# Spreading the merge pieces over slots 0, 1, 2, 4, 5, 6 of each block, with the statistics and bias tasks in slots 3 and 7

A Trainium2 kernel in raw Bass, reviewed for correctness before it was run.

## The reference

~~~python
import numpy as np
import jax
import jax.numpy as jnp
def _softmax(x, axis=-1):
    return jax.nn.softmax(x, axis=axis)
def _gelu(x):
    return jax.nn.gelu(x, approximate=True)
def _silu(x):
    return jax.nn.silu(x)
def _sigmoid(x):
    return jax.nn.sigmoid(x)
def _layernorm(x, axis=-1, eps=1e-5):
    m = jnp.mean(x, axis=axis, keepdims=True)
    v = jnp.var(x, axis=axis, keepdims=True)
    return (x - m) / jnp.sqrt(v + eps)
def _scatter_add(tgt, idx, src, axis=0):
    return tgt.at[idx].add(src)
def _segment_sum(src, seg, n):
    return jax.ops.segment_sum(src, seg, n)
kernel_name = 'mk_conv_preact_d2_conv_nchw192_2dbabe'
def setup_inputs(seed: int = 0):
    np.random.seed(seed)
    _w = jnp.asarray
    def _rec_inputs():
        import jax
        import jax.numpy as jnp
        _gk = jax.random.key(seed)
        x = -0.0002221 + 1 * jax.random.normal(jax.random.fold_in(_gk, 1), (8, 192, 128, 128), jnp.float32)
        return x
    x = _rec_inputs()
    def _L0_conv_setup():
        import jax, jax.numpy as jnp
        import numpy as np
        B, C, H, W = (8, 192, 128, 128)
        NH, WS, PS = (6, 8, 8)
        HD = C // NH
        SCALE = HD ** (-0.5)
        def _rel_pos_log(ws):
            coords = np.stack(np.meshgrid(np.arange(ws), np.arange(ws), indexing='ij'))
            cf = coords.reshape(2, -1)
            rp = (cf[:, :, None] - cf[:, None, :]).transpose(1, 2, 0).astype(np.float32)
            return jnp.asarray(np.sign(rp) * np.log1p(np.abs(rp)))
        key = jax.random.key(seed)
        ks = jax.random.split(key, 8)
        s = 0.02
        return {'x': jax.random.normal(ks[0], (B, C, H, W), jnp.float32), 'V_w': jax.random.normal(ks[1], (C, C), jnp.float32) * s, 'V_b': jnp.zeros((C,), jnp.float32), 'QK_w': jax.random.normal(ks[2], (2 * C, C), jnp.float32) * s, 'QK_b': jnp.zeros((2 * C,), jnp.float32), 'proj_w': jax.random.normal(ks[3], (C, C), jnp.float32) * s, 'proj_b': jnp.zeros((C,), jnp.float32), 'meta_w1': jax.random.normal(ks[4], (2, 256), jnp.float32) * s, 'meta_b1': jnp.zeros((256,), jnp.float32), 'meta_w2': jax.random.normal(ks[5], (256, NH), jnp.float32) * s, 'meta_b2': jnp.zeros((NH,), jnp.float32)}
    _L0_conv_all = _L0_conv_setup()
    _L0_conv_in = {k: v for k, v in _L0_conv_all.items() if k in ('V_w', 'V_b', 'QK_w', 'QK_b', 'proj_w', 'proj_b', 'meta_w1', 'meta_b1', 'meta_w2', 'meta_b2', )}
    del _L0_conv_all
    def _L1_conv_setup():
        import jax, jax.numpy as jnp
        from jax import lax
        import numpy as np
        B, C, H, W = (16, 192, 128, 128)
        key = jax.random.key(seed)
        k1, k2, k3 = jax.random.split(key, 3)
        x = jax.random.normal(k1, (B, C, H, W), dtype=jnp.float32)
        fan_in = C
        bound = 1.0 / np.sqrt(fan_in)
        merge_w = jax.random.uniform(k2, (C, C, 1, 1), dtype=jnp.float32, minval=-bound, maxval=bound)
        merge_b = jax.random.uniform(k3, (C,), dtype=jnp.float32, minval=-bound, maxval=bound)
        return {'x': x, 'merge_w': merge_w, 'merge_b': merge_b}
    _L1_conv_all = _L1_conv_setup()
    _L1_conv_in = {k: v for k, v in _L1_conv_all.items() if k in ('merge_w', 'merge_b', )}
    del _L1_conv_all
    return {
        "x": x,
        "L0_conv_V_w": _L0_conv_in["V_w"],
        "L0_conv_V_b": _L0_conv_in["V_b"],
        "L0_conv_QK_w": _L0_conv_in["QK_w"],
        "L0_conv_QK_b": _L0_conv_in["QK_b"],
        "L0_conv_proj_w": _L0_conv_in["proj_w"],
        "L0_conv_proj_b": _L0_conv_in["proj_b"],
        "L0_conv_meta_w1": _L0_conv_in["meta_w1"],
        "L0_conv_meta_b1": _L0_conv_in["meta_b1"],
        "L0_conv_meta_w2": _L0_conv_in["meta_w2"],
        "L0_conv_meta_b2": _L0_conv_in["meta_b2"],
        "L1_conv_merge_w": _L1_conv_in["merge_w"],
        "L1_conv_merge_b": _L1_conv_in["merge_b"],
    }
def reference(x, L0_conv_V_w, L0_conv_V_b, L0_conv_QK_w, L0_conv_QK_b, L0_conv_proj_w, L0_conv_proj_b, L0_conv_meta_w1, L0_conv_meta_b1, L0_conv_meta_w2, L0_conv_meta_b2, L1_conv_merge_w, L1_conv_merge_b):
    import jax
    import jax.numpy as jnp
    def _L0_conv_ref(x, V_w, V_b, QK_w, QK_b, proj_w, proj_b, meta_w1, meta_b1, meta_w2, meta_b2):
        import jax, jax.numpy as jnp
        import numpy as np
        B, C, H, W = (8, 192, 128, 128)
        NH, WS, PS = (6, 8, 8)
        HD = C // NH
        SCALE = HD ** (-0.5)
        def _rel_pos_log(ws):
            coords = np.stack(np.meshgrid(np.arange(ws), np.arange(ws), indexing='ij'))
            cf = coords.reshape(2, -1)
            rp = (cf[:, :, None] - cf[:, None, :]).transpose(1, 2, 0).astype(np.float32)
            return jnp.asarray(np.sign(rp) * np.log1p(np.abs(rp)))
        N = WS * WS
        v = jnp.einsum('bchw,oc->bohw', x, V_w) + V_b[None, :, None, None]
        qk = jnp.einsum('bchw,oc->bohw', x, QK_w) + QK_b[None, :, None, None]
        qkv = jnp.concatenate([qk, v], axis=1)
        t = qkv.transpose(0, 2, 3, 1).reshape(B, H // WS, WS, W // WS, WS, 3 * C)
        wins = t.transpose(0, 1, 3, 2, 4, 5).reshape(-1, N, 3 * C)
        B_ = wins.shape[0]
        qkv3 = wins.reshape(B_, N, 3, NH, HD).transpose(2, 0, 3, 1, 4)
        q, k, vv = (qkv3[0] * SCALE, qkv3[1], qkv3[2])
        cg = N // (PS * PS)
        qp = q.reshape(B_, NH, cg, PS, PS, HD).transpose(0, 1, 2, 5, 3, 4)
        kp = k.reshape(B_, NH, cg, PS, PS, HD).transpose(0, 1, 2, 5, 3, 4)
        o = jnp.fft.irfft2(jnp.fft.rfft2(qp) * jnp.fft.rfft2(kp), s=(PS, PS))
        o = o.transpose(0, 1, 2, 4, 5, 3).reshape(B_, NH, N, HD)
        rp = _rel_pos_log(WS)
        bias = jax.nn.relu(rp @ meta_w1 + meta_b1) @ meta_w2 + meta_b2
        bias = bias.transpose(2, 0, 1)
        attn = jnp.einsum('bhnd,bhmd->bhnm', o, vv) + bias[None]
        attn = jax.nn.softmax(attn, axis=-1)
        y = jnp.einsum('bhnm,bhmd->bhnd', attn, vv).transpose(0, 2, 1, 3).reshape(B_, N, C)
        y = y.reshape(B, H // WS, W // WS, WS, WS, C).transpose(0, 1, 3, 2, 4, 5).reshape(B, H, W, C)
        y = y.transpose(0, 3, 1, 2)
        return jnp.einsum('bchw,oc->bohw', y, proj_w) + proj_b[None, :, None, None]
    def _L1_conv_ref(x, merge_w, merge_b):
        import jax, jax.numpy as jnp
        from jax import lax
        import numpy as np
        B, C, H, W = (16, 192, 128, 128)
        c = x.shape[1]
        dn = lax.conv_dimension_numbers(x.shape, (c, 1, 3, 3), ('NCHW', 'OIHW', 'NCHW'))
        lap = jnp.array([[0.0, -1.0, 0.0], [-1.0, 4.0, -1.0], [0.0, -1.0, 0.0]], dtype=x.dtype)
        lap_k = jnp.broadcast_to(lap.reshape(1, 1, 3, 3), (c, 1, 3, 3))
        edges = lax.conv_general_dilated(x, lap_k, window_strides=(1, 1), padding=((1, 1), (1, 1)), dimension_numbers=dn, feature_group_count=c)
        out = x + edges
        dn1 = lax.conv_dimension_numbers(out.shape, merge_w.shape, ('NCHW', 'OIHW', 'NCHW'))
        y = lax.conv_general_dilated(out, merge_w, window_strides=(1, 1), padding='VALID', dimension_numbers=dn1)
        return y + merge_b[None, :, None, None]
    def _gn(v, G=32, eps=1e-5):
        B_, C_, H_, W_ = v.shape
        g = v.reshape(B_, G, C_ // G, H_, W_)
        m = jnp.mean(g, axis=(2, 3, 4), keepdims=True)
        s = jnp.var(g, axis=(2, 3, 4), keepdims=True)
        return ((g - m) / jnp.sqrt(s + eps)).reshape(v.shape)
    def _ln_c(v, eps=1e-6):
        m = jnp.mean(v, axis=1, keepdims=True)
        s = jnp.var(v, axis=1, keepdims=True)
        return (v - m) / jnp.sqrt(s + eps)
    def _ln_t(v, eps=1e-5):
        m = jnp.mean(v, axis=-1, keepdims=True)
        s = jnp.var(v, axis=-1, keepdims=True)
        return (v - m) / jnp.sqrt(s + eps)
    def _to_tokens(v):
        B_, C_, H_, W_ = v.shape
        return v.reshape(B_, C_, H_ * W_).transpose(0, 2, 1)
    def _from_tokens(t, like):
        B_, C_, H_, W_ = like.shape
        return t.transpose(0, 2, 1).reshape(B_, C_, H_, W_)
    x = x + _L0_conv_ref(_gn(x), L0_conv_V_w, L0_conv_V_b, L0_conv_QK_w, L0_conv_QK_b, L0_conv_proj_w, L0_conv_proj_b, L0_conv_meta_w1, L0_conv_meta_b1, L0_conv_meta_w2, L0_conv_meta_b2)
    x = x + _L1_conv_ref(_gn(x), L1_conv_merge_w, L1_conv_merge_b)
    return x
_drawn_inputs = setup_inputs
def setup_inputs(seed=0):
    import zlib
    import numpy as np
    out = dict(_drawn_inputs(seed))
    spreads = {'L0_conv_V_b': (0.0, 0.798),
     'L0_conv_QK_b': (0.0, 0.8),
     'L0_conv_proj_b': (0.0, 0.341),
     'L0_conv_meta_b1': (0.0, 2.0),
     'L0_conv_meta_b2': (0.0, 2.0)}
    factors = {'L0_conv_V_w': 8.0,
     'L0_conv_QK_w': 8.0,
     'L0_conv_proj_w': 4.933,
     'L0_conv_meta_w1': 22.067,
     'L0_conv_meta_w2': 8.0,
     'L1_conv_merge_b': 4.473}
    for name, (base, spread) in spreads.items():
        noise = np.random.default_rng([zlib.crc32(name.encode()), seed]).standard_normal(out[name].shape)
        drawn = base * np.exp(spread * noise) if base else spread * noise
        out[name] = jnp.asarray(drawn.astype(out[name].dtype))
    for name, factor in factors.items():
        out[name] = (out[name] * factor).astype(out[name].dtype)
    return out
~~~

## The kernel before

This version passed the check below.

Parts that the change does not touch are left out, as marked.

~~~python
from contextlib import ExitStack
import numpy as np
import concourse.bass as bass
from concourse import mybir
F32 = mybir.dt.float32
F32R = mybir.dt.float32r
ALU = mybir.AluOpType
ACT = mybir.ActivationFunctionType
AX = mybir.AxisListType
C = 192
CA, CB = 128, 64
NH, HD, WS = 6, 32, 8
N = WS * WS
QK, QKV = 2 * C, 3 * C
G, CG, GP = 32, 6, 4
EPS = 1e-5
NF = 94
HID = 256
STAT = 512
LOAD = 1024
NLOAD = 3
BIAS_ROWS = (64, 96)
PIECES = 6
STENCIL_LAG, MERGE_LAG = 18, 19
def fourier():
    n = np.arange(WS)
    rows, cols = np.meshgrid(n, n, indexing="ij")
    forward, inverse = [], []
    scale = HD ** -0.5 / N
    for u in range(WS):
        for v in range(WS):
            if (-u % WS, -v % WS) < (u, v):
                continue
            theta = (2 * np.pi / WS * ((u * rows + v * cols) % WS)).ravel()
            c, s = np.cos(theta), np.sin(theta)
            if (-u % WS, -v % WS) == (u, v):
                forward.append(np.round(c))
                inverse.append(scale * np.round(c))
            else:
                forward += [c, -s, c - s]
                inverse += [2 * scale * (c + s), 2 * scale * (s - c), -2 * scale * s]
    return np.array(forward).T, np.array(inverse)
def constants():
    forward, inverse = fourier()
    coords = np.stack(np.meshgrid(np.arange(WS), np.arange(WS), indexing="ij")).reshape(2, -1)
    rp = (coords[:, :, None] - coords[:, None, :]).astype(np.float32)
    rp = np.sign(rp) * np.log1p(np.abs(rp))
    channel, part = np.arange(C), np.arange(G * GP)
    twice = np.concatenate([channel, channel[CA:]])
    return {
        "fwd": np.tile(forward, (2, 1)),
        "inv": inverse,
        "rp": rp.transpose(0, 2, 1).reshape(2, N * N),
        "ident": np.eye(128),
        "part_mates": (part[:, None] // GP == part[None] // GP) / GP,
        "part_spread": (part[:, None] // GP == twice[None] // CG) / GP,
        "mates": (channel[:, None] // CG == twice[None] // CG) / CG,
    }
def merge_blocks(weight):
    t = weight.T
    aa, ab, ba, bb = t[:CA, :CA], t[:CA, CA:], t[CA:, :CA], t[CA:, CA:]
    none_a, none_b, none_s = np.zeros((CA, CB)), np.zeros((CB, CA)), np.zeros((CB, CB))
    from_a = np.concatenate([aa, ab, none_a, none_a, ab], axis=1)
    from_b = np.concatenate([np.concatenate([ba, none_b]), np.concatenate([none_b, ba]),
                             np.block([[bb, none_s], [none_s, bb]])], axis=1)
    return np.stack([from_a, from_b])
def proj_blocks(weight):
    t = weight.T
    aa, ab, ba, bb = t[:CA, :CA], t[:CA, CA:], t[CA:, :CA], t[CA:, CA:]
    none, square, wide = np.zeros((CA, CB)), np.zeros((CB, CB)), np.zeros((CB, CA))
    corner = np.concatenate([bb, square], axis=1)
    return np.concatenate([aa, np.concatenate([ba, wide]), np.concatenate([wide, ba]),
                           np.concatenate([ab, none], axis=1),
                           np.concatenate([corner, wide]), np.concatenate([wide, corner])], axis=1)
def program(nc, x, out, w):
    B, _, H, W = x.shape
    assert W == 128 and H == 128
    NP = H * W // 128
    SPAIRS = W // 16
    SD = SPAIRS // 2
    NS = H // WS
    PAIRS, STRIPS = B * NP, B * NS
    DOUBLES = PAIRS // 2
    PW = W + 2
    GS = CG * H * W // GP
    NL = GS // LOAD
    PER = LOAD // STAT
    BLOCKS = STRIPS + MERGE_LAG
    x1_dram = nc.dram_tensor("x1_dram", x.shape, F32, kind="Internal").ap()
    with ExitStack() as ctx:
        def sb(name, shape, dtype=F32):
            return ctx.enter_context(nc.sbuf_tensor(name, shape, dtype))
        def ps(name, banks):
            return ctx.enter_context(nc.psum_tensor(name, [128, 512 * banks], F32))
        def sem(name):
            return ctx.enter_context(nc.semaphore(name))
# ... lines 97 to 122 left out
        SA, SB = 10 * PW, 6 * PW
# ... lines 124 to 133 left out
        at += 3072
        x1s = late[:, at:at + 4 * WS * W].rearrange("p (t k n) -> p t k n", t=2, k=2)
        rp, hid = late[0:2, 0:N * N], late[:, N * N:3 * N * N].rearrange("p (t n) -> p t n", t=2)
        at = 3 * N * N
        mb1, mw2 = late[:, at:at + 2], late[:, at + 2:at + 2 + 2 * NH].rearrange("p (t h) -> p t h", t=2)
        mw1, mb2 = late[0:2, at + 16:at + 16 + HID], late[0:1, at + 16 + HID:at + 16 + HID + N * NH]
        b_q, b_t, b_s = ps("b_q", 2), ps("b_t", 4), ps("b_s", 2)
        first = 512 - QKV // 2
        q_out, v_psum = b_q[:, first:first + QK], b_q[:, first + QK:first + QKV]
        q_banks = b_t.rearrange("p (q c) -> p q c", q=4)
        o_out_ps, scores, b_r = b_q[:, 0:6 * N], b_s[:, 512 - 6 * N:512 + 6 * N], b_s[:, 0:512]
        vt_out = q_banks[:, 2, :].rearrange("p (i t n) -> p i t n", i=2, t=2)
        const_in, pos_in = sem("const_in"), sem("pos_in")
        ld_in = [sem(f"ld_in{k}") for k in range(NLOAD)]
        strip_in = [sem(f"strip_in{k}") for k in range(3)]
        x1_sent = [sem(f"x1_sent{k}") for k in range(2)]
        src_in = [sem(f"src_in{k}") for k in range(3)]
        out_sent = [sem(f"out_sent{k}") for k in range(2)]
        ones_done, split_zero, hid_mm, hid_relu, pos_mm, pos_done = map(sem, (
            "ones_done", "split_zero", "hid_mm", "hid_relu", "pos_mm", "pos_done"))
        ld_read, g1_aggr, g1_dev, norm0_w, g2_mean, g2_dev, norm1_w = map(sem, (
            "ld_read", "g1_aggr", "g1_dev", "norm0_w", "g2_mean", "g2_dev", "norm1_w"))
        dve_chain, var_done, sqrt_done = map(sem, ("dve_chain", "var_done", "sqrt_done"))
        m_mm, m_read, a_read = sem("m_mm"), sem("m_read"), sem("a_read")
        v_mm, qkv_mm, t_mm, vT_mm, s_mm, pT_mm, y_mm, proj_mm, o_mm = map(sem, (
            "v_mm", "qkv_mm", "t_mm", "vT_mm", "s_mm", "pT_mm", "y_mm", "proj_mm", "o_mm"))
        lo_out, prod_done, s_out, max_done, sum_done, rec_done, x1_done = map(sem, (
            "lo_out", "prod_done", "s_out", "max_done", "sum_done", "rec_done", "x1_done"))
        v_out, hi_out, qh_out, vT_out, exp_done, pT_out, yT_out, o_out = map(sem, (
            "v_out", "hi_out", "qh_out", "vT_out", "exp_done", "pT_out", "yT_out", "o_out"))
        xh_done, xl_done, xhl_done = map(sem, ("xh_done", "xl_done", "xhl_done"))
        sub_done, norm_done = map(sem, ("sub_done", "norm_done"))
        border_w, diag_done, nb_done, z_done = map(sem, ("border_w", "diag_done", "nb_done", "z_done"))
        loads = [
            (wq[:, 0], w["wqkvT"][0:CA]), (wq[0:CB, 1], w["wqkvT"][CA:C]), (wq[CB:128, 1], w["wqkvT"][CA:C]),
            (wp[:, :, :].rearrange("p k n -> p (k n)"), w["proj"]),
            (wm[:, 0], w["merge"][0]), (wm[:, 1], w["merge"][1]),
            (mates[:, 0], w["mates"][0:CA]), (mates[0:CB, 1], w["mates"][CA:C]),
            (part_mates[:, :], w["part_mates"]), (part_spread[:, :], w["part_spread"]),
            (pb[:, 0:1], w["projb"][0:CA]), (pb[0:CB, 1:2], w["projb"][CA:C]),
            (mb[:, 0:1], w["mergeb"][0:CA]), (mb[0:CB, 1:2], w["mergeb"][CA:C]), (mb[CB:128, 1:2], w["mergeb"][CA:C]),
            (qkvb[:, :], w["qkvb"]), (fwd[:, :], w["fwd"]), (inv[:, :], w["inv"]), (ident[:, :], w["ident"]),
        ]
        pos_loads = [
            (rp, w["rp"]), (mw1, w["w1"]), (mb1, w["b1"]),
            (mw2, w["w2"].rearrange("(t p) h -> p t h", p=128)), (mb2, w["b2"]),
        ]
        def m_task(it):
            blk, ph = divmod(it, 8)
            if ph < PIECES:
                v = blk - MERGE_LAG
                return ("piece", v, ph) if 0 <= v < STRIPS else None
            img, at_blk = divmod(blk, NS)
            if at_blk == 1 and 1 <= img <= B:
                return (("mean", "dev")[ph - 6], img - 1, 0)
            if at_blk == 2 and ph == 6 and 1 <= img <= B:
                return ("mbias", img - 1, 0)
            if at_blk == 12 and 0 <= img < B - 1:
                return (("gmean", "gspread")[ph - 6], img + 1, 0)
            if at_blk == 14 and 0 <= img < B - 1:
                return ("bias", img + 1, ph - 6)
            return None
        iterations = range(-4, 8 * BLOCKS)
        ALONE = PAIRS + 2 * 8
        m_count, d_count, a_count = {-5: 4}, {-5: 4}, {-5: 0}
        for it in iterations:
            by_act = it >= ALONE and it % 8 < 4
            m_count[it] = m_count[it - 1] + (m_task(it) is not None)
            d_count[it] = d_count[it - 1] + (m_task(it) is not None and not by_act)
            a_count[it] = a_count[it - 1] + (m_task(it) is not None and by_act)
        def m_region(it):
            return b_q[:, 0:256] if it >= ALONE and it % 2 else b_s[:, 512:832]
        def m_wait(eng, it):
            eng.wait_ge(m_read, d_count[it])
            if a_count[it]:
                eng.wait_ge(a_read, a_count[it])
        def doubles():
            def counted(j):
                return (j, j + 1) if 0 <= j < DOUBLES else None
            for j in range(-2, 4 * BLOCKS):
                yield j, lambda lag, j=j: counted(j - lag)
        def mats(par, k):
            t, i = divmod(k, 3)
            return mn[:, par, t, i * 128:(i + 1) * 128]
        def windows(t, h):
            u, half = divmod(h, 2)
            return xs[0:CA if t == 0 else CB, t, u % 3, :].rearrange(
                "p (r w c) -> p w r c", r=WS, c=WS)[:, half * 8:half * 8 + 8]
        def tokens(o, t, h, up=0):
            lo = up
            return o[lo:lo + (CA if t == 0 else CB), h % 2, :].rearrange("p (w r c) -> p w r c", w=8, c=WS)
        block = ctx.enter_context(nc.Block())
        @block.sync
        def _(sp):
            def stat_load(n):
                b, c = divmod(n, NL)
                flat = x[b].rearrange("(g c) h w -> g (c h w)", g=G).rearrange("g (s n) -> (g s) n", s=GP)
                if n >= NLOAD:
                    sp.wait_ge(ld_read, n - NLOAD + 1)
                sp.dma_start(ld[:, n % NLOAD, :], flat[:, c * LOAD:(c + 1) * LOAD]).then_inc(ld_in[n % NLOAD], 16)
            def rows(tensor, lo, up):
                return tensor[lo:up].rearrange("p (r c) -> p r c", c=W)
            def strip_load(u):
                b, s = divmod(u, NS)
                at = bass.ds(s * WS, WS)
                if u >= 3:
                    sp.wait_ge(x1_done, (u - 2) * SD)
                sp.dma_start(rows(xs[:, 0, u % 3, :], 0, CA), x[b, 0:CA, at, :]).then_inc(strip_in[u % 3], 16)
                sp.dma_start(rows(xs[:, 1, u % 3, :], 0, CB), x[b, CA:C, at, :]).then_inc(strip_in[u % 3], 16)
            def x1_store(u):
                b, s = divmod(u, NS)
                at = bass.ds(s * WS, WS)
                sp.wait_ge(x1_done, (u + 1) * SD)
                sp.dma_start(x1_dram[b, 0:CA, at, :], rows(x1s[:, 0, u % 2, :], 0, CA)).then_inc(x1_sent[u % 2], 16)
                sp.dma_start(x1_dram[b, CA:C, at, :], rows(x1s[:, 1, u % 2, :], 0, CB)).then_inc(x1_sent[u % 2], 16)
            def source_load(v):
                b, s = divmod(v, NS)
                if v >= 3:
                    m_wait(sp, 8 * (v - 3 + MERGE_LAG) + PIECES - 1)
                for n in (v, v + 1) if s + 1 < NS else (v,):
                    sp.wait_ge(x1_sent[n % 2], 32 * (n // 2 + 1))
                for tensor, part, chan, first, count in (
                        (src_a, slice(0, CA), slice(0, CA), s * WS - 1, 10),
                        (src_b, slice(0, CB), slice(CA, C), s * WS - 1, 6),
                        (src_b, slice(CB, 128), slice(CA, C), s * WS + 3, 6)):
                    lo, up = max(first, 0), min(first + count, H)
                    sp.dma_start(tensor[v % 3][part, lo - first:up - first, 1:W + 1],
                                 x1_dram[b, chan, lo:up, :]).then_inc(src_in[v % 3], 16)
            def result_store(v):
                b, s = divmod(v, NS)
                m_wait(sp, 8 * (v + MERGE_LAG) + PIECES - 1)
                for o, part, chan, first, count in (
                        (res_a, slice(0, CA), slice(0, CA), s * WS, 8),
                        (res_b, slice(0, CB), slice(CA, C), s * WS, 4),
                        (res_b, slice(CB, 128), slice(CA, C), s * WS + 4, 4)):
                    sp.dma_start(out[b, chan, first:first + count, :],
                                 o[part, v % 2, :].rearrange("p (r c) -> p r c", c=W)).then_inc(out_sent[v % 2], 16)
            for n in range(NLOAD):
                stat_load(n)
            for dst, src in pos_loads:
                sp.dma_start(dst, src).then_inc(pos_in, 16)
            for dst, src in loads:
                sp.dma_start(dst, src).then_inc(const_in, 16)
            for n in range(NLOAD, NL):
                stat_load(n)
            strip_load(0)
            strip_load(1)
            stat_load(NL)
            stat_load(NL + 1)
            for blk in range(BLOCKS + 1):
                v = blk - MERGE_LAG - 1
                if 0 <= v < STRIPS:
                    if blk < BLOCKS:
                        sp.wait_ge(m_mm, m_count[8 * blk + 1])
                    result_store(v)
                v = blk - STENCIL_LAG + 1
                if 0 <= v < STRIPS:
                    sp.wait_ge(m_mm, m_count[8 * blk + 3])
                    source_load(v)
                img, c = divmod(blk + 1, NS)
                if 2 * c < NL and img + 1 < B:
                    stat_load((img + 1) * NL + 2 * c)
                    sp.wait_ge(m_mm, m_count[8 * blk + 5])
                    stat_load((img + 1) * NL + 2 * c + 1)
                if 1 <= blk <= STRIPS:
                    x1_store(blk - 1)
                if blk + 2 < STRIPS:
                    strip_load(blk + 2)
            for k in range(2):
                sp.wait_ge(out_sent[k], 48 * STRIPS // 2)
        @block.tensor
        def _(pe):
            mm = nc.tensor.matmul
            pe.wait_ge(pos_in, 16 * len(pos_loads))
            pe.wait_ge(const_in, 16 * len(loads))
            pe.wait_ge(ones_done, 1)
            for k in range(N * N // 512):
                for t in range(2):
                    if k:
                        pe.wait_ge(hid_relu, 2 * k + t - 1)
# ... lines 314 to 320 left out
            def group_spread(b):
# ... lines 322 to 325 left out
                mm(m_out[:, 2:4], part_spread[:, CA:256], gst[:, 0:2], start=True, stop=True).then_inc(m_mm, 1)
            def bias(b, part):
                pe.wait_ge(norm0_w, b + 1)
                lo, up = part * QKV // 2, (part + 1) * QKV // 2
# ... lines 330 to 333 left out
            for m in range(N):
# ... lines 335 to 338 left out
                elif m == 40:
                    bias(0, 0)
                elif m == 52:
                    pe.wait_ge(m_read, 3)
                    bias(0, 1)
                for t in range(2):
                    for side in range(2):
                        mm(b_q[side * N:(side + 1) * N, m * 3:(m + 1) * 3], hid[:, t, m * N:(m + 1) * N],
                           mw2[:, t, side:NH:2], start=(m == 0 and t == 0), stop=False, skip_group_check=True)
            for side in range(2):
                last = mm(b_q[side * N:(side + 1) * N, 0:3 * N], ones[0:1, 0:N],
                          mb2.rearrange("p (m h) -> p m h", h=NH)[:, :, side:NH:2], start=False, stop=True,
                          skip_group_check=True)
            last.then_inc(pos_mm, 1)
            def channels(field, width):
                for o, lo in ((m_out[:, 0:width], 0), (m_out[:, 2:2 + width], CA)):
                    mm(o, mates[:, 0, lo:lo + 128], sm[:, field:field + width, 0], start=True, stop=False)
                    last = mm(o, mates[0:CB, 1, lo:lo + 128], sm[0:CB, field:field + width, 1], start=False, stop=True)
                last.then_inc(m_mm, 1)
            def merge_bias(par):
                a, b = sm[:, 2, 0:1], sm[:, 2, 1:2]
                mm(m_out[:, 0:1], mats(par, 0), a, start=True, stop=False)
                mm(m_out[:, 0:1], mats(par, 3), b, start=False, stop=True)
                mm(m_out[:, 1:2], mats(par, 1), a, start=True, stop=False)
                mm(m_out[:, 1:2], mats(par, 2), a, start=False, stop=False)
                mm(m_out[:, 1:2], mats(par, 5), b, start=False, stop=True).then_inc(m_mm, 1)
            def piece(v, p, it):
                par, k, o = v // NS % 2, v % 2, m_region(it)[:, 0:256]
                alone = it >= ALONE
                if p == 0:
                    pe.wait_ge(z_done, 3 * (v + 1))
                if p < 4:
                    mm(o, mats(par, 0), za[:, k, p * 256:(p + 1) * 256], start=True, stop=False)
                    at = p % 2 * 256
                    last = mm(o, mats(par, 3 + p // 2), zb[:, k, at:at + 256], start=False, stop=not alone)
                    if alone:
                        last = mm(o.rearrange("p (r c) -> p r c", c=W), ident[:, :],
                                  src_a[v % 3][:, 2 * p + 1:2 * p + 3, 1:W + 1], start=False, stop=True)
                    last.then_inc(m_mm, 1)
                else:
                    at = (p - 4) * 256
                    mm(o, mats(par, 1), za[:, k, at:at + 256], start=True, stop=False)
                    mm(o, mats(par, 2), za[:, k, 512 + at:512 + at + 256], start=False, stop=False)
                    mm(o, mats(par, 5), zb[:, k, at:at + 256], start=False, stop=True).then_inc(m_mm, 1)
            pe.wait_ge(m_read, 4)
            pe.wait_ge(pos_done, 1)
            def m_slot(it, pair):
                task = m_task(it)
                if not task:
                    return
                kind, at, p = task
                m_wait(pe, it - 2 if it > ALONE else it - 1)
                if pair(2):
                    pe.wait_ge(s_out, pair(2)[1])
                if kind == "piece":
                    piece(at, p, it)
                elif kind == "mean":
                    pe.wait_ge(g2_mean, at + 1)
                    channels(0, 2)
                elif kind == "dev":
                    pe.wait_ge(g2_dev, at + 1)
                    channels(4, 1)
                elif kind == "mbias":
                    pe.wait_ge(norm1_w, at + 1)
                    merge_bias(at % 2)
                elif kind == "gmean":
                    group_mean(at)
                elif kind == "gspread":
                    group_spread(at)
                else:
                    bias(at, p)
            def qkv(i):
                h, par = i // 4, i // NP % 2
                at = slice(i % 4 * 128, i % 4 * 128 + 128)
                products = [(xh, wnh, 0), (xh, wnl, 0), (xhb, wnh, 1), (xl, wnh, 0), (xhl, wnl, 1)]
                for lo, up, done in ((QKV // 2, QKV, v_mm), (0, QKV // 2, qkv_mm)):
                    o = b_q[:, first + lo:first + up]
                    for k, (xx, ww, t) in enumerate(products):
                        last = mm(o, xx[:, h % 2, at], ww[:, par, t, lo:up], start=(k == 0), stop=(k == 4))
                    last.then_inc(done, 1)
            def project(o, k):
                both = yT[:, 0:2, :, :].rearrange("p i w (r c) -> p r (i w) c", c=WS)
                mm(o, wp[:, k, :], both, start=True, stop=False)
                rest = yT[:, 2, :, :].rearrange("p w (r c) -> p r w c", c=WS)
                for i in range(2):
                    last = mm(o.rearrange("p (r i w c) -> p i r w c", r=WS, i=2, w=2)[:, i], wp[:, k + 1 + i, :], rest,
                              start=False, stop=(i == 1))
                return last
            for j, pair in doubles():
                if pair(0):
                    if j % 2 == 0:
                        h = j // 2
                        pe.wait_ge(xh_done, 3 * (h + 1))
                        pe.wait_ge(xl_done, h + 1)
                        pe.wait_ge(xhl_done, h + 1)
                    qkv(2 * j)
                m_slot(2 * j, pair)
                if pair(4):
                    pe.wait_ge(yT_out, pair(4)[1])
                    if pair(2):
                        pe.wait_ge(s_out, pair(2)[1])
# ... lines 440 to 454 left out
                if pair(3):
                    k, n = pair(3)
                    pe.wait_ge(norm_done, n)
                    if pair(1) and not pair(0):
                        pe.wait_ge(prod_done, pair(1)[1])
                    for i in range(2):
# ... lines 461 to 469 left out
                if pair(3):
# ... lines 471 to 474 left out
                    for i in range(2):
                        for h in range(NH):
                            for win in range(2):
                                rows = slice(win * N, (win + 1) * N)
                                q, c = (h * HD, i * N) if h < 4 else (i * N + (h - 4) * HD, 2 * N)
                                last = mm(q_banks[q:q + HD, 2 + win, c:c + N],
                                          vs[rows, (2 * k + i) % 8, h * HD:(h + 1) * HD],
# ... lines 482 to 493 left out
                if pair(0):
                    pe.wait_ge(lo_out, 2 * j + 2)
                    for i in range(2):
                        if i == 1 and pair(3):
                            pe.wait_ge(yT_out, pair(3)[1])
                        elif i == 1:
# ... lines 500 to 525 left out
        def _(dve):
            V = nc.vector
# ... lines 528 to 533 left out
            def variance(var, t):
                link(V.tensor_scalar(var, var, EPS, None, ALU.add))
                V.tensor_copy(t, var).then_inc(var_done, 1)
                roots[0] += 1
# ... lines 538 to 568 left out
            def scaled():
                for t in range(2):
                    last = V.tensor_scalar(wn[:, t, :], wq[:, t, :], cst[:, 4, t:t + 1], None, ALU.mult)
                link(last)
            def rounded(par):
# ... lines 574 to 579 left out
            def minus_mean():
                for t in range(2):
                    last = V.tensor_scalar(negmean[:, t, :], ones[:, :], cst[:, 0, t:t + 1], -1.0, ALU.mult, ALU.mult)
                last.then_inc(norm0_w, 1)
            def bias(par, part, count):
                dve.wait_ge(m_mm, count)
                first, second = (slice(row, row + 1) for row in BIAS_ROWS)
# ... lines 587 to 592 left out
            for par in range(2):
                V.tensor_scalar(wnh[CB:128, par, 1, :], ones[CB:128, 0:1].broadcast_to([CB, QKV]), 0.0, None, ALU.mult)
                last = V.tensor_scalar(xhb[CB:128, par, :], ones[CB:128, 0:1].broadcast_to([CB, 512]), 0.0, None,
                                       ALU.mult)
            link(last)
# ... lines 598 to 614 left out
            minus_mean()
            bias(0, 0, 3)
            bias(0, 1, 4)
            dve.wait_ge(pos_mm, 1)
            V.tensor_copy(posb[:, :, :], b_q[:, 0:N * 3].rearrange("p (m t) -> p t m", t=3)).then_inc(pos_done, 1)
            dve.wait_ge(pos_done, 1)
            def scored(j):
                return probs[:, j % 2, :, :]
            units = ((src_a, 0, za, 0), (src_b, 0, zb, 0), (src_a, 4, za, 512))
            def diagonal(v, unit):
# ... lines 625 to 643 left out
            def border(v):
                s = v % NS
                for t, src in ((0, src_a), (1, src_b)):
                    tile = src[v % 3]
                    count = (10, 6)[t]
                    last = V.tensor_scalar(tile[:, :, 0:PW:PW - 1], ones[:, 0:1].unsqueeze(2).broadcast_to([128, count, 2]),
                                    sm[:, 2, t:t + 1], None, ALU.mult)
                if s in (0, NS - 1):
                    for t, src, part, row in ((0, src_a, slice(0, 128), (0, 9)[s > 0]),
                                              (1, src_b, (slice(0, CB), slice(CB, 128))[s > 0], (0, 5)[s > 0])):
                        last = V.tensor_scalar(src[v % 3][part, row, 1:W + 1], ones[part, 0:1].broadcast_to(
                            [part.stop - part.start, W]), sm[part, 2, t:t + 1], None, ALU.mult)
                last.then_inc(border_w, 1)
            def result(v, p, it):
                par = v // NS % 2
                if (p == 0 or (p == 4 and it >= ALONE)) and v >= 2:
                    dve.wait_ge(out_sent[v % 2], 48 * (v // 2))
                t, r, at = (0, 2 * p + 1, p * 256) if p < 4 else (1, 2 * (p - 4) + 1, (p - 4) * 256)
                V.scalar_tensor_tensor(
                    out=(res_a, res_b)[t][:, v % 2, at:at + 256].rearrange("p (r c) -> p r c", c=W),
# ... lines 664 to 669 left out
            def m_result(it):
                task = m_task(it)
                if not task:
                    return
                kind, at, p = task
                if kind == "piece" and it >= ALONE and p < 4:
                    return
                dve.wait_ge(m_mm, m_count[it])
                if kind == "piece":
                    result(at, p, it)
                elif kind == "mean":
                    link(V.tensor_copy(sm[:, 2:4, :], m_out[:, 0:4].rearrange("p (t f) -> p f t", t=2)))
                    link(V.tensor_tensor(sm[:, 4, :], sm[:, 0, :], sm[:, 2, :], ALU.subtract))
                    V.tensor_tensor(sm[:, 4, :], sm[:, 4, :], sm[:, 4, :], ALU.mult).then_inc(g2_dev, 1)
                    V.tensor_copy(sm[:, 7, :], sm[:, 3, :]).then_inc(m_read, 1)
                elif kind == "dev":
                    V.tensor_tensor(sm[:, 5, 0:1], m_out[:, 0:1], sm[:, 3, 0:1], ALU.add)
                    V.tensor_tensor(sm[:, 5, 1:2], m_out[:, 2:3], sm[:, 3, 1:2], ALU.add).then_inc(m_read, 1)
                    dve.wait_ge(m_read, m_count[it])
                    variance(sm[:, 5, :], sm[:, 4, :])
                elif kind == "mbias":
                    V.tensor_tensor(mc[:, at % 2, :], mb[:, :], m_out[:, 0:2], ALU.subtract).then_inc(m_read, 1)
                elif kind == "gmean":
                    group_dev(at, m_count[it])
                elif kind == "gspread":
                    group_channels(m_count[it])
                else:
                    bias(at % 2, p, m_count[it])
            def edges(it):
                blk, ph = divmod(it, 8)
                v = blk - STENCIL_LAG
                if 0 <= v < STRIPS:
                    if ph == 0:
                        diagonal(v, 0)
# ... lines 704 to 717 left out
            def borders(it):
                blk, ph = divmod(it, 8)
                v = blk - STENCIL_LAG + 1
                if ph == 7 and 0 <= v < STRIPS:
                    border(v)
            def statistics(it):
                blk, ph = divmod(it, 8)
                img, c = divmod(blk, NS)
                if blk >= 0 and img + 1 < B and 2 * c < NL and ph % 2:
                    n = 4 * c + ph // 2
                    stat_read((img + 1) * NL + n // PER, n % PER)
                u = blk - 2
                if 0 <= u < STRIPS:
                    if u % NS == NS - 1:
                        if ph == 0:
# ... lines 733 to 744 left out
            def norms(it):
                blk, ph = divmod(it, 8)
                img, c = divmod(blk, NS)
                if blk >= 0 and img + 1 < B and c == 12 and ph == 0:
                    group_parts(img + 1)
                if blk >= 0 and img + 1 < B and c == 13:
                    if ph == 1:
                        group_root()
                    elif ph == 2:
                        scaled()
                    elif ph == 3:
                        rounded((img + 1) % 2)
                    elif ph == 4:
                        remainder((img + 1) % 2)
                    elif ph == 5:
                        minus_mean()
                if c == 2 and 1 <= img <= B:
                    par = (img - 1) % 2
                    if ph == 1:
                        root(sm[:, 5, :], sm[:, 6, :], sm[:, 7, :], sm[:, 4, :])
                    elif ph == 2:
                        for t in range(2):
                            last = V.tensor_scalar(mn[:, par, t, :], wm[:, t, :], sm[:, 7, t:t + 1], None, ALU.mult)
                        last.then_inc(norm1_w, 1)
            def remainders(i):
                dve.wait_ge(hi_out, i + 1)
                V.tensor_tensor(qkl[:, i % 2, :], q_out, qkh[:, i % 2, :].bitcast(F32), ALU.subtract).then_inc(lo_out, 1)
            for j, pair in doubles():
# ... lines 773 to 801 left out
                if pair(4):
                    i, n = pair(4)
                    u, col = i // SD, (i % SD) * 32
                    if i % SD == 0 and u >= 2:
                        dve.wait_ge(x1_sent[u % 2], 32 * (u // 2))
                    dve.wait_ge(proj_mm, n)
# ... lines 808 to 819 left out
                h = (j + 2) // 2
                if j % 2 == 1 and 0 <= h < PAIRS // 4:
                    dve.wait_ge(xh_done, 3 * h + 1)
                    V.tensor_tensor(tokens(xhl, 1, h, CB), windows(1, h), tokens(xhl, 1, h).bitcast(F32), ALU.subtract
# ... lines 824 to 829 left out
        def _(act):
            A = nc.scalar
            roots = [0]
            def copy(o, i):
                return A.activation(o, i, ACT.Copy)
            def sqrt(o, i):
                roots[0] += 1
# ... lines 837 to 839 left out
            for k in range(N * N // 512):
                for t in range(2):
                    act.wait_ge(hid_mm, 2 * k + t + 1)
                    A.activation(hid[:, t, k * 512:(k + 1) * 512], b_t[:, t * 512:(t + 1) * 512], ACT.Relu,
                                 bias=mb1[:, t:t + 1]).then_inc(hid_relu, 1)
            sqrt(cst[:, 3, :], cst[:, 2, :])
            act.wait_ge(split_zero, 1)
            def a_result(it):
                task = m_task(it)
                if it >= ALONE and task and task[0] == "piece" and task[2] < 4:
                    _, v, p = task
                    if p == 0:
                        act.wait_ge(out_sent[v % 2], 48 * (v // 2))
                    act.wait_ge(m_mm, m_count[it])
                    A.activation(res_a[:, v % 2, p * 256:(p + 1) * 256], m_region(it)[:, 0:256], ACT.Identity,
                                 bias=mc[:, v // NS % 2, 0:1]).then_inc(a_read, 1)
            def split(h, k):
                if 0 <= h < PAIRS // 4:
# ... lines 858 to 871 left out
            for j, pair in doubles():
                blk, ph = divmod(2 * j, 8)
                img, c = divmod(blk, NS)
                if ph == 0 and c == 13 and 0 <= img < B - 1:
                    sqrt(cst[:, 3, :], cst[:, 2, :])
                if ph == 0 and c == 2 and 1 <= img <= B:
                    sqrt(sm[:, 6, :], sm[:, 4, :])
                h = (j + 2) // 2
                a_result(2 * j)
                if pair(0):
                    v_copy(2 * j)
                    high(2 * j)
                split(h, 0 if j % 2 == 0 else 2)
                if pair(0):
                    v_copy(2 * j + 1)
# ... lines 887 to 913 left out
        def _(pool):
            P = nc.gpsimd
            P.memset(sm[:, :, :], 0.0)
            P.memset(ones[:, :], 1.0).then_inc(ones_done, 1)
            for j, pair in doubles():
# ... lines 919 to 924 left out
                h = (j + 2) // 2
                if j % 2 == 1 and 0 <= h < PAIRS // 4:
                    pool.wait_ge(xh_done, 3 * h + 2)
                    P.tensor_tensor(tokens(xl, 0, h), windows(0, h), tokens(xh, 0, h).bitcast(F32), ALU.subtract
# ... lines 929 to 935 left out
def kernel(**inputs):
# ... lines 937 to 940 left out
    arrays = {
        "x": x,
        "wqkvT": np.concatenate([a["L0_conv_QK_w"], a["L0_conv_V_w"]]).T,
        "qkvb": np.concatenate([a["L0_conv_QK_b"], a["L0_conv_V_b"]])[None],
        "proj": proj_blocks(a["L0_conv_proj_w"]),
        "projb": a["L0_conv_proj_b"][:, None],
        "merge": merge_blocks(a["L1_conv_merge_w"][:, :, 0, 0]),
        "mergeb": a["L1_conv_merge_b"][:, None],
        "w1": a["L0_conv_meta_w1"],
        "b1": a["L0_conv_meta_b1"].reshape(-1, 128).T,
        "w2": a["L0_conv_meta_w2"],
        "b2": np.tile(a["L0_conv_meta_b2"], N)[None],
# ... lines 953 to 956 left out
    w = {name: nc.dram_tensor("in_" + name, value.shape, F32, kind="ExternalInput").ap()
         for name, value in arrays.items()}
    out = nc.dram_tensor("out", x.shape, F32, kind="ExternalOutput").ap()
    program(nc, w["x"], out, w)
    r = run_bass_kernel_spmd(nc, [{"in_" + name: value for name, value in arrays.items()}], core_ids=[0])
    return r.results[0]["out"]
~~~

## The change

Each block has eight merge slots. The six merge pieces used to fill the first six and the small mean, deviation and bias matmuls the last two; now they are spread as three pieces, one small task, three pieces, one small task, so that the load on the engines is more even. In the tail, where the merge runs alone, consecutive pieces still alternate between two PSUM regions. A helper, `earlier`, finds the previous occupied slot so that TensorE may run one task ahead of the readers.

~~~diff
--- before.py
+++ after.py
@@ -19,9 +19,10 @@
 STAT = 512
 LOAD = 1024
 NLOAD = 3
 BIAS_ROWS = (64, 96)
-PIECES = 6
+SLOTS = (0, 1, 2, 4, 5, 6)
+FINAL = SLOTS[-1]
 STENCIL_LAG, MERGE_LAG = 18, 19
 def fourier():
     n = np.arange(WS)
     rows, cols = np.meshgrid(n, n, indexing="ij")
@@ -179,31 +180,36 @@
             (mw2, w["w2"].rearrange("(t p) h -> p t h", p=128)), (mb2, w["b2"]),
         ]
         def m_task(it):
             blk, ph = divmod(it, 8)
-            if ph < PIECES:
+            if ph in SLOTS:
                 v = blk - MERGE_LAG
-                return ("piece", v, ph) if 0 <= v < STRIPS else None
+                return ("piece", v, SLOTS.index(ph)) if 0 <= v < STRIPS else None
             img, at_blk = divmod(blk, NS)
             if at_blk == 1 and 1 <= img <= B:
-                return (("mean", "dev")[ph - 6], img - 1, 0)
-            if at_blk == 2 and ph == 6 and 1 <= img <= B:
+                return (("mean", "dev")[ph // 4], img - 1, 0)
+            if at_blk == 2 and ph == 7 and 1 <= img <= B:
                 return ("mbias", img - 1, 0)
             if at_blk == 12 and 0 <= img < B - 1:
-                return (("gmean", "gspread")[ph - 6], img + 1, 0)
+                return (("gmean", "gspread")[ph // 4], img + 1, 0)
             if at_blk == 14 and 0 <= img < B - 1:
-                return ("bias", img + 1, ph - 6)
+                return ("bias", img + 1, ph // 4)
             return None
         iterations = range(-4, 8 * BLOCKS)
         ALONE = PAIRS + 2 * 8
         m_count, d_count, a_count = {-5: 4}, {-5: 4}, {-5: 0}
         for it in iterations:
-            by_act = it >= ALONE and it % 8 < 4
+            by_act = it >= ALONE and it % 8 in SLOTS[:4]
             m_count[it] = m_count[it - 1] + (m_task(it) is not None)
             d_count[it] = d_count[it - 1] + (m_task(it) is not None and not by_act)
             a_count[it] = a_count[it - 1] + (m_task(it) is not None and by_act)
         def m_region(it):
-            return b_q[:, 0:256] if it >= ALONE and it % 2 else b_s[:, 512:832]
+            return b_q[:, 0:256] if it >= ALONE and it % 8 in SLOTS[1::2] else b_s[:, 512:832]
+        def earlier(it):
+            k = it - 1
+            while it > ALONE + 1 and not m_task(k):
+                k -= 1
+            return k - 1 if it > ALONE + 1 else k
         def m_wait(eng, it):
             eng.wait_ge(m_read, d_count[it])
             if a_count[it]:
                 eng.wait_ge(a_read, a_count[it])
@@ -248,9 +254,9 @@
                 sp.dma_start(x1_dram[b, CA:C, at, :], rows(x1s[:, 1, u % 2, :], 0, CB)).then_inc(x1_sent[u % 2], 16)
             def source_load(v):
                 b, s = divmod(v, NS)
                 if v >= 3:
-                    m_wait(sp, 8 * (v - 3 + MERGE_LAG) + PIECES - 1)
+                    m_wait(sp, 8 * (v - 3 + MERGE_LAG) + FINAL)
                 for n in (v, v + 1) if s + 1 < NS else (v,):
                     sp.wait_ge(x1_sent[n % 2], 32 * (n // 2 + 1))
                 for tensor, part, chan, first, count in (
                         (src_a, slice(0, CA), slice(0, CA), s * WS - 1, 10),
@@ -260,9 +266,9 @@
                     sp.dma_start(tensor[v % 3][part, lo - first:up - first, 1:W + 1],
                                  x1_dram[b, chan, lo:up, :]).then_inc(src_in[v % 3], 16)
             def result_store(v):
                 b, s = divmod(v, NS)
-                m_wait(sp, 8 * (v + MERGE_LAG) + PIECES - 1)
+                m_wait(sp, 8 * (v + MERGE_LAG) + FINAL)
                 for o, part, chan, first, count in (
                         (res_a, slice(0, CA), slice(0, CA), s * WS, 8),
                         (res_b, slice(0, CB), slice(CA, C), s * WS, 4),
                         (res_b, slice(CB, 128), slice(CA, C), s * WS + 4, 4)):
@@ -386,9 +392,9 @@
                 task = m_task(it)
                 if not task:
                     return
                 kind, at, p = task
-                m_wait(pe, it - 2 if it > ALONE else it - 1)
+                m_wait(pe, earlier(it))
                 if pair(2):
                     pe.wait_ge(s_out, pair(2)[1])
                 if kind == "piece":
                     piece(at, p, it)
~~~

## The check

The check is the build for the chip, then a run in the instruction-level simulator with its race detector on. The run must end, and the outputs must be finite and agree with the reference within bounds. The ways it can end:

A. it passes
B. a data race: two accesses to the same memory (SBUF, PSUM or DRAM) that nothing orders, a PSUM bank conflict among them
C. a semaphore race: a wait that different increments can meet, or an increment or clear that is not ordered with a wait and can change what the wait sees
D. deadlock or hang: instructions wait on each other for ever, whether the build finds the cycle, the simulator stops, or the run times out
E. NaN or inf turns up in an output or on the way
F. wrong values: finite, but they differ from the reference by more than the check allows
G. a read of memory that was never written or still holds another tile's data, or an access out of bounds
H. the build refuses the kernel: no space, an operand or instruction that the hardware rules do not allow, or a check of the builder such as low-precision accumulation
I. the chip stops the program with an error

## The review, before the run

**Constants.** B=8, NS=16, STRIPS=128, PAIRS=1024, and ALONE=1040, which is the start of block 130.

**Slot mapping, safe.** `SLOTS.index(ph)` gives p=0..5 at phases 0, 1, 2, 4, 5, 6. `by_act` covers phases 0, 1, 2, 4, which are exactly p<4, so `d_count` and `a_count` still match the increments from `m_result` and `a_result`. `ph // 4` gives 0 at phase 3 and 1 at phase 7.

**Stores and source loads, safe.** Both wait with `FINAL`=6, which covers every piece of the strip. That protects `res_a`, `res_b` and the three `src` tiles.

**Small tasks before the tail.**
- `gmean` at block 12 phase 3 follows `group_parts` at phase 0.
- `bias` at block 14 follows `minus_mean` at block 13 phase 5.
- `mbias` at phase 7 follows the `mn` scaling at phase 2.
- The `border` at phase 7 of the block with `mean` still comes after it on VectorE.
- `mean` moves from phase 6 to phase 3. It needs `g2_mean`, which `statistics` raises in lines not shown. If the aggregate came at phase 3 or later, VectorE would wait for a matmul that waits for VectorE. The `if ph == 0` branch for the last strip suggests it runs early. This is the main deadlock risk.

**Ordinary iterations, safe.** Up to ALONE+1, `earlier` returns `it - 1`, so TensorE waits for every earlier task's reader. `mbias` directly before p0 is therefore ordered there, and so is the use of `mc`.

**The tail.** `earlier` returns k-1, where k is the last occupied slot, so one task may remain unread. That is right only if task k uses the other PSUM region. Block 130 goes:
- 1040 p0 `b_s`, 1041 p1 `b_q`, 1042 p2 `b_s`, 1043 empty.
- 1044 p3 `b_q`: k=1042, waits through 1041. Good.
- 1045 p4 `b_s`: waits through 1043. Good.
- 1046 p5 `b_q`: waits through 1044. Good.
- 1047 `mbias` of image 7, in `m_out`: waits through 1045. Good.
- 1048 p0 of strip 112 in `b_s[:, 512:768]`: k=1047, so it waits only through 1046.

The last step is the weak one. Iteration 1047 is the one small task inside the tail, and it makes the alternation `b_s`, `b_s`. The definition of `m_out` is left out, but the small tasks share the `b_s` merge region. TensorE may therefore start p0 while VectorE still has to read `m_out[:, 0:2]` for `mc`. The Trainium skill's page "PSUM — Partial Sum Buffer" says that a TensorE write and a VectorE read on one bank and quadrant collide.

There is a second consequence. `a_result(1048)` reads `bias=mc[:, v // NS % 2, 0:1]`, here `mc[:, 1]`, after waiting only on `out_sent` and `m_mm`. VectorE writes that column at 1047. Here the only chain from that write to ScalarE would run through TensorE's wait on `m_read`, which does not include 1047.

The old schedule had `mbias` at 1046 and an empty 1047, and p0 at 1048 waited through `it - 2` = 1046. Both accesses were ordered.

**Could another wait close it?** p0 also waits for `z_done >= 339`. That helps only if VectorE raises the last count for strip 112 after `m_result(1047)`. The rest of `edges` is hidden. Nine stencil steps, three per unit, fit fourteen hidden lines with the last one at phase 6, which leaves phase 7 to `borders`. That is before 1047. Only a final stencil at phase 7, placed behind `m_result`, would save it.

**Rest.** Stencil buffers stay ordered by p5's `m_mm` wait in the previous block. Shapes, dtypes and arithmetic are unchanged.

Least trust: `return k - 1 if it > ALONE + 1 else k` at it=1048.

A 11%, B 71%, C 2%, D 12%, E 1%, F 2%, G 0.5%, H 0.3%, I 0.2%.

Forecast: B

## The result

The version failed with a data race.

~~~text
PsumBankConflict: PSUM bank conflict (core 0): PE WRITE(b_s) and the earlier DVE READ(b_s) both use PSUM bank 7, partitions 0-31, and nothing orders them: the earlier instruction is DVE instruction #8088 and engine PE is only synchronized with DVE instructions through #8087. Two engines may not access one 2048-byte PSUM bank within the same 32-partition quadrant at the same time, reads included and whether or not their bytes overlap (here partitions 0-127 on DVE and 0-127 on PE): the bank is one single-ported RAM per partition and the hardware does not arbitrate. On trn2 the NEFF runs to completion and NRT reports TRAINIUM_NC_ERROR_TYPE_PSUM_COLLISION (NRT_EXEC_COMPLETED_WITH_ERR, code 1004), a colliding read can return corrupted data and a colliding Activation or DVE write is mostly dropped; measured for every pairing of a PE write, an Activation read or write and a DVE read or write in one block, clean across quadrants and across banks. Order the two with a semaphore wait, or put them on different banks. (neuron-cc's scheduler fences such pairs, in a pass concourse does not run; Tile serializes the accesses to each PSUM bank.)
Prior Instruction I-86651 : DVE TensorTensor wait:S[m_mm]>=728 out=[dt.float32@mc_set+2:[[4, 128], [1, 2]]] in=[dt.float32@mb_set:[[2, 128], [1, 2]], dt.float32@b_s_set+512:[[1024, 128], [1, 2]]] op=AluOpType.subtract  update:S[m_read]++1
Current Instruction I-71275 :  PE Matmult wait:S[z_done]>=339 out=[dt.float32@b_s_set+512:[[1024, 128], [1, 256]]] in=[dt.float32@late_set+6240:[[16480, 128], [1, 256]], dt.float32@mn_set+768:[[1536, 128], [1, 128]]] start_tensor_calc=True stop_tensor_calc=False tile_size=(128, 128) tile_position=(0, 0) 
~~~

## The repair

A later version passed the same check. Against the failing version:

~~~diff
--- before.py
+++ after.py
@@ -197,24 +197,26 @@
         iterations = range(-4, 8 * BLOCKS)
         ALONE = PAIRS + 2 * 8
         m_count, d_count, a_count = {-5: 4}, {-5: 4}, {-5: 0}
         for it in iterations:
             by_act = it >= ALONE and it % 8 in SLOTS[:4]
             m_count[it] = m_count[it - 1] + (m_task(it) is not None)
             d_count[it] = d_count[it - 1] + (m_task(it) is not None and not by_act)
             a_count[it] = a_count[it - 1] + (m_task(it) is not None and by_act)
         def m_region(it):
-            return b_q[:, 0:256] if it >= ALONE and it % 8 in SLOTS[1::2] else b_s[:, 512:832]
+            return b_q[:, 0:256] if other_region(it) else b_s[:, 512:832]
+        def other_region(it):
+            return it >= ALONE and it % 8 in SLOTS[1::2]
         def earlier(it):
             k = it - 1
-            while it > ALONE + 1 and not m_task(k):
+            while k >= 0 and not (m_task(k) and other_region(k) == other_region(it)):
                 k -= 1
-            return k - 1 if it > ALONE + 1 else k
+            return k if k >= 0 else -5
         def m_wait(eng, it):
             eng.wait_ge(m_read, d_count[it])
             if a_count[it]:
                 eng.wait_ge(a_read, a_count[it])
         def doubles():
             def counted(j):
                 return (j, j + 1) if 0 <= j < DOUBLES else None
             for j in range(-2, 4 * BLOCKS):
                 yield j, lambda lag, j=j: counted(j - lag)
~~~

## Why

**The fault.** The cause is in `earlier`, in the lines `while it > ALONE + 1 and not m_task(k):` and `return k - 1 if it > ALONE + 1 else k`. In the tail they take the last occupied slot k and let its reader stay unwaited. Unless another wait covers that reader, this is safe only if slot k used the other PSUM region, and `earlier` never asks which region k used.

**The trip.**
- ALONE is 1040, so iteration 1047 is block 130, phase 7.
- There `m_task` returns `("mbias", img - 1, 0)` for image 7. Its matmuls write `m_out`, which the tool shows at `b_s_set+512`.
- Iteration 1048 is block 131, phase 0: piece 0 of strip 131 - 19 = 112. Phase 0 is not in `SLOTS[1::2]`, which is (1, 4, 6), so `m_region` gives `b_s[:, 512:832]`.
- Two neighbouring tasks therefore share one region. For 1048, k is 1047 and the wait goes only through 1046.

**The message fits number by number.**
- The DVE wait `S[m_mm]>=728` is `m_count[1047]`: 4 to begin with, 672 pieces (112 strips by 6), and 52 small tasks. Those are 16 `mean` and `dev`, 8 `mbias`, 14 `gmean` and `gspread`, and 14 `bias`.
- Its output `mc_set+2` is `mc[:, 1, :]`, since 7 % 2 is 1.
- The PE wait `S[z_done]>=339` is 3 * (112 + 1), and `mn_set+768` is parity 1.
- `b_s` follows two banks of `b_q` and four of `b_t`, so its column 512 opens bank 7.

PE is ordered with DVE through #8087, and the read of `m_out` is #8088. Nothing makes the piece wait for that read.

The version before had `mbias` at 1046 and nothing at 1047. Its wait at 1048, through `it - 2` = 1046, covered the read.

**The repair.** The cure is the pair `while k >= 0 and not (m_task(k) and other_region(k) == other_region(it)):` and `return k if k >= 0 else -5`. The search now stops at the last task in the same region and waits through it. For 1048 that is 1047, so PE waits on `m_read` until the subtraction into `mc` is done.

For 1044 to 1047 the new search gives 1041, 1042, 1044 and 1045. These are the same counts as before, so the one-task lead stays.

The `else -5` branch supplies the starting counts where no such task exists, as at 1041, the first use of `b_q` by a piece. `other_region` only gives the test in `m_region` a name, and the regions themselves do not change.

This cures the fault: a real wait now orders the read before the write. It also orders the write of `mc[:, 1, :]` before ScalarE's `bias=mc[:, v // NS % 2, 0:1]` at 1048. That chain runs through PE's wait on `m_read`, the piece's increment of `m_mm`, and ScalarE's wait on `m_mm`.

**Not settled.** Which of PE's waits reaches #8087 is not visible. Whether the checker would also have reported the `mc` access was not run. The repaired version keeps the other moved slots and `FINAL` and passes, so they are not faults by themselves.

## On a chip

Yes, it would do harm whenever the two accesses meet: the Trainium skill's PSUM page says that a TensorE write and a VectorE read on one bank and quadrant are not arbitrated, raise a collision error and can return wrong data. Even without an overlap in time, the code lets the piece overwrite the first columns of `m_out` before they are read, which would put a wrong merge bias for image 7 into `mc`. How often the timing lets this happen is not shown.

## The review in hindsight

The forecast and the place were both right. The deciding step was to walk block 130 slot by slot and test the tacit rule "That is right only if task k uses the other PSUM region". Nine slots were listed, 1040 to 1048, one of them empty, and the one small task inside the tail broke the alternation at 1048. Comparing with the old schedule, in which 1047 was empty, showed why the same lead had been safe.

The review placed `m_out` in `b_s` by inference. The tool's operand `b_s_set+512` confirms it.

Two doubts stayed open in the review. It asked whether `z_done >= 339` could order the read, and argued that the last stencil step falls before phase 7. The message settles this: the matmul carries that very wait and is still unordered with #8088. It also called the move of `mean` to phase 3 the main deadlock risk. The repaired version keeps that move and passes, so the risk was not real.

The second race it named, on `mc` between VectorE and ScalarE, was not reported; the message names the bank conflict alone.

## What to carry to other kernels

When a producer may run one task ahead because tasks alternate between two buffers, compute its wait for that buffer from the last task that used the same buffer (in PSUM, the same bank), not from a fixed distance in slots, and check the other data the tasks share separately. After moving tasks to other slots, list the buffer of each consecutive occupied slot across block boundaries, and look for two neighbours that share one. One rare task among the alternating ones can break the alternation, and an empty slot in the old schedule may have hidden it.
